# A change to a kernel

A Trainium2 kernel in Tile for eight cores. Each change is traced through the code before it is run; then its result is given, and at the end why.

## The inputs

From the reference program:

~~~python
kernel_name = 'mk_adj_preln_d1_adj_r2_899ddf'
_drawn_inputs = setup_float32
def setup_float32(seed: int=0):
    np.random.seed(seed)
    _w = jnp.asarray
    def _rec_inputs():
        import jax
        import jax.numpy as jnp
        _gk = jax.random.key(0)
        x = 7.22e-05 + 1 * jax.random.normal(jax.random.fold_in(_gk, 1), (4096, 512), jnp.float32)
        _a = jax.random.bernoulli(jax.random.fold_in(_gk, 2), 0.000976562, (4096, 4096))
        _af = _a.astype(jnp.float32)
        adj = _af
        return (x, adj)
    x, adj = _rec_inputs()
    def _L0_gnn_setup():
        import jax, jax.numpy as jnp
        import numpy as np
        N = 4096
        D = 512
        key = jax.random.key(0)
        ks = jax.random.split(key, 13)
        w_scale = 1.0 / np.sqrt(D)
        inp = {'query': jax.random.normal(ks[0], (N, D), dtype=jnp.float32), 'key': jax.random.normal(ks[1], (N, D), dtype=jnp.float32), 'value': jax.random.normal(ks[2], (N, D), dtype=jnp.float32), 'adj_matrix': jax.random.randint(ks[3], (N, N), 0, 2).astype(jnp.float32), 'Wq': jax.random.normal(ks[4], (D, D), dtype=jnp.float32) * w_scale, 'bq': jax.random.normal(ks[5], (D,), dtype=jnp.float32) * 0.01, 'Wk': jax.random.normal(ks[6], (D, D), dtype=jnp.float32) * w_scale, 'bk': jax.random.normal(ks[7], (D,), dtype=jnp.float32) * 0.01, 'Wv': jax.random.normal(ks[8], (D, D), dtype=jnp.float32) * w_scale, 'bv': jax.random.normal(ks[9], (D,), dtype=jnp.float32) * 0.01, 'Wm': jax.random.normal(ks[10], (D, D), dtype=jnp.float32) * w_scale, 'bm': jax.random.normal(ks[11], (D,), dtype=jnp.float32) * 0.01}
        return inp
    _L0_gnn_all = _L0_gnn_setup()
    _L0_gnn_in = {k: v for k, v in _L0_gnn_all.items() if k in ('key', 'value', 'Wq', 'bq', 'Wk', 'bk', 'Wv', 'bv', 'Wm', 'bm')}
    del _L0_gnn_all
    return {'x': x, 'adj': adj, 'L0_gnn_key': _L0_gnn_in['key'], 'L0_gnn_value': _L0_gnn_in['value'], 'L0_gnn_Wq': _L0_gnn_in['Wq'], 'L0_gnn_bq': _L0_gnn_in['bq'], 'L0_gnn_Wk': _L0_gnn_in['Wk'], 'L0_gnn_bk': _L0_gnn_in['bk'], 'L0_gnn_Wv': _L0_gnn_in['Wv'], 'L0_gnn_bv': _L0_gnn_in['bv'], 'L0_gnn_Wm': _L0_gnn_in['Wm'], 'L0_gnn_bm': _L0_gnn_in['bm']}
def setup_float32(seed=0):
    import zlib
    import numpy as np
    out = dict(_drawn_inputs(seed))
    spreads = {}
    factors = {'L0_gnn_bq': 45.838, 'L0_gnn_bk': 64.0, 'L0_gnn_bv': 6.794, 'L0_gnn_bm': 6.348}
    for name, (base, spread) in spreads.items():
        noise = np.random.default_rng([zlib.crc32(name.encode()), seed]).standard_normal(out[name].shape)
        drawn = base * np.exp(spread * noise) if base else spread * noise
        out[name] = jnp.asarray(drawn.astype(out[name].dtype))
    for name, factor in factors.items():
        out[name] = (out[name] * factor).astype(out[name].dtype)
    return out
def setup_inputs():
    return {k: jnp.asarray(v).astype(jnp.bfloat16) for k, v in setup_float32(0).items()}
~~~

## The kernel

This version passes the check below.

~~~python
import contextlib
import ml_dtypes
import numpy as np
import concourse.bass as bass
from concourse import mybir
CORES = ("core_a", "core_b", "hbm")
def input_shard_spec():
    return {
        "x": (CORES, None),
        "adj": (CORES, None),
        "L0_gnn_Wv": (None, ("core_a", "core_b")),
        "L0_gnn_Wm": ("hbm", None),
    }
def kernel(tc, ins, outs):
    nc = tc.nc
    bf = mybir.dt.bfloat16
    f32 = mybir.dt.float32
    ALU = mybir.AluOpType
    ACT = mybir.ActivationFunctionType
    ENG = mybir.EngineType
    P = 128
    N, D = 4096, 512
    NB = 4
    DC = D // P
    W = 1024
    NJ = N // W
    MC = N // P
    H = 256
    DOWN, UP = 1e-9, 1e9
    QS = DOWN / 64.0
    TINY = 1e-5 * DOWN
    u16 = mybir.dt.uint16
    out = outs[0]
    x, adj = ins["x"], ins["adj"]
    key, value = ins["L0_gnn_key"], ins["L0_gnn_value"]
    Wq, bq = ins["L0_gnn_Wq"], ins["L0_gnn_bq"]
    Wk, bk = ins["L0_gnn_Wk"], ins["L0_gnn_bk"]
    Wv, bv = ins["L0_gnn_Wv"], ins["L0_gnn_bv"]
    Wm, bm = ins["L0_gnn_Wm"], ins["L0_gnn_bm"]
    eye = nc.inline_tensor(np.eye(P, dtype=ml_dtypes.bfloat16), name="eye")
    ALL = {ENG.PE, ENG.SP, ENG.Pool, ENG.DVE, ENG.Activation}
    with contextlib.ExitStack() as st:
        const = st.enter_context(tc.sbuf_pool(name="const", bufs=1))
        work = st.enter_context(tc.sbuf_pool(name="work", bufs=2))
        zpool = st.enter_context(tc.sbuf_pool(name="zpool", bufs=3))
        ps_s = st.enter_context(tc.psum_pool(name="ps_s", bufs=1))
        ps_u = st.enter_context(tc.psum_pool(name="ps_u", bufs=2))
        ps_m = st.enter_context(tc.psum_pool(name="ps_m", bufs=2))
        st.enter_context(tc.manual_schedule(engines=ALL))
        def ctile(shape, dt, name, tag=None):
            return const.tile(shape, dt, name=name, tag=tag or name)
        turn = [0]
        def two_banks(shape):
            turn[0] ^= 1
            return ps_s.tile(shape, f32, name=f"ps{turn[0]}")
        x_sb = ctile([P, NB, D], bf, "x_sb")
        xr = x[:, :].rearrange("(b p) d -> p b d", p=P)
        Wq_sb = ctile([P, DC, D], bf, "Wq_sb")
        Wk_sb = ctile([P, DC, D], bf, "Wk_sb")
        Wqr = Wq[:, :].rearrange("(c p) d -> p c d", p=P)
        Wkr = Wk[:, :].rearrange("(c p) d -> p c d", p=P)
        nc.sync.dma_start(out=Wq_sb[:, 0:2, :], in_=Wqr[:, 0:2, :])
        nc.scalar.dma_start(out=Wk_sb[:, 0:2, :], in_=Wkr[:, 0:2, :])
        nc.sync.dma_start(out=x_sb[:, 0:2, :], in_=xr[:, 0:2, :])
        for c in (2, 3):
            nc.scalar.dma_start(out=Wk_sb[:, c, :], in_=Wkr[:, c, :])
            nc.sync.dma_start(out=Wq_sb[:, c, :], in_=Wqr[:, c, :])
        ident = ctile([P, P], bf, "ident")
        nc.gpsimd.dma_start(out=ident[:], in_=eye[:, :])
        bcol = [ctile([P, DC], bf, f"bcol{i}") for i in range(3)]
        bm_bc = ctile([P, D], bf, "bm_bc")
        def load_bias(i, t):
            with nc.allow_non_contiguous_dma(reason="bias columns"):
                nc.gpsimd.dma_start(out=bcol[i][:], in_=t[:].rearrange("(c p) -> p c", p=P))
        load_bias(0, bq)
        load_bias(1, bk)
        keyT = [ctile([P, DC, W], bf, f"keyT{j}") for j in range(NJ)]
        adj_sb = [ctile([P, N], bf, f"adj{b}") for b in range(NB)]
        def load_key(i):
            nc.sync.dma_start_transpose(out=keyT[i // 2][:, :, (i % 2) * 512:(i % 2 + 1) * 512],
                                        in_=key[i * 512:(i + 1) * 512, :])
        def load_adj(b, j):
            js = slice(j * W, (j + 1) * W)
            nc.sync.dma_start(out=adj_sb[b][:, js], in_=adj[b * P:(b + 1) * P, js])
        nc.sync.dma_start(out=x_sb[:, 2:4, :], in_=xr[:, 2:4, :])
        for j in range(NJ):
            load_key(2 * j)
            if j:
                load_adj(0, j)
            load_key(2 * j + 1)
            if not j:
                load_adj(0, j)
            load_adj(1, j)
            if j == 1:
                load_adj(2, 0)
        val = [ctile([P, 8, D], bf, f"val{j}") for j in range(4)]
        WmT = ctile([P, DC, H], bf, "WmT")
        Wv_sb = ctile([P, DC, P], bf, "Wv_sb")
        def load_val(j, eng=nc.sync):
            eng.dma_start(out=val[j][:], in_=value[j * W:(j + 1) * W, :].rearrange("(c p) d -> p c d", p=P))
        nc.sync.dma_start_transpose(out=WmT[:], in_=Wm[:, :])
        nc.sync.dma_start(out=Wv_sb[:], in_=Wv[:, :].rearrange("(c p) d -> p c d", p=P))
        nc.sync.dma_start(out=adj_sb[2][:, W:], in_=adj[2 * P:3 * P, W:])
        load_val(0)
        warm = ctile([P, 512], bf, "warm")
        nc.vector.memset(warm[:], 0.0)
        eps = ctile([P, 1], f32, "eps")
        nc.vector.memset(eps[:], 1e-5)
        for i in range(9):
            pw = ps_u.tile([P, 512], f32, name="pu")
            nc.tensor.matmul(pw[:], warm[:, 0:P], warm[:], start=True, stop=True)
        stats = ctile([P, NB, 6], f32, "stats")
        mv = ctile([P, NB, 2], f32, "mv")
        rstd = ctile([P, NB], f32, "rstd")
        nmr = ctile([P, NB], f32, "nmr")
        hT = ctile([P, DC, D], bf, "hT")
        def norm_stats(h2):
            bs = slice(2 * h2, 2 * h2 + 2)
            for b in (2 * h2, 2 * h2 + 1):
                nc.vector.bn_stats(out=stats[:, b, :], in_=x_sb[:, b, :])
            for b in (2 * h2, 2 * h2 + 1):
                nc.vector.bn_aggr(out=mv[:, b, :], in_=stats[:, b, :])
            nc.scalar.activation(rstd[:, bs], mv[:, bs, 1], ACT.Sqrt, bias=eps[:])
        def norm_apply(h2):
            bs = slice(2 * h2, 2 * h2 + 2)
            nc.vector.reciprocal(rstd[:, bs], rstd[:, bs])
            nc.vector.scalar_tensor_tensor(out=nmr[:, bs], in0=mv[:, bs, 0], scalar=-1.0, in1=rstd[:, bs],
                                           op0=ALU.mult, op1=ALU.mult)
            hs = []
            for b in (2 * h2, 2 * h2 + 1):
                h = work.tile([P, D], bf, name="h")
                nc.scalar.activation(h[:], x_sb[:, b, :], ACT.Relu, bias=nmr[:, b:b + 1], scale=rstd[:, b:b + 1])
                hs.append(h)
            return hs
        def flip(b, h, copy):
            pt = ps_m.tile([P, D], bf, name="pt")
            for c in range(DC):
                nc.tensor.transpose(pt[:, c * P:(c + 1) * P], h[:, c * P:(c + 1) * P], ident[:])
            copy(hT[:, :, b * P:(b + 1) * P], pt[:].rearrange("p (c n) -> p c n", c=DC))
        norm_stats(0)
        h01 = norm_apply(0)
        A = ctile([P, DC, D], bf, "A", "A")
        pa = [two_banks([P, 2, D]) for _ in range(2)]
        def a_part(c, d):
            nc.tensor.matmul(pa[d // 2][:, d % 2, :], Wq_sb[:, c, d * P:(d + 1) * P], Wk_sb[:, c, :],
                             start=c == 0, stop=c == DC - 1)
        for c in (0, 1):
            for d in range(DC):
                a_part(c, d)
        bq_bc = ctile([P, DC, P], bf, "bq_bc")
        nc.vector.tensor_copy(bq_bc[:], bcol[0][:, :].unsqueeze(2).to_broadcast([P, DC, P]))
        for d in range(DC):
            a_part(2, d)
        for d in range(DC):
            a_part(3, d)
            if d % 2 == 1:
                nc.vector.tensor_copy(A[:, d - 1, :], pa[d // 2][:, 0, :])
                nc.scalar.copy(A[:, d, :], pa[d // 2][:, 1, :])
        flip(0, h01[0], nc.vector.tensor_copy)
        flip(1, h01[1], nc.scalar.copy)
        pc = ps_m.tile([P, 12], f32, name="pt")
        for d in range(DC):
            for c in range(DC):
                nc.tensor.matmul(pc[:, d:d + 1], Wk_sb[:, c, d * P:(d + 1) * P], bcol[0][:, c:c + 1], start=c == 0, stop=c == DC - 1)
        for d in range(DC):
            for c in range(DC):
                nc.tensor.matmul(pc[:, 4 + d:5 + d], Wq_sb[:, c, d * P:(d + 1) * P], bcol[1][:, c:c + 1], start=c == 0, stop=c == DC - 1)
        for c in range(DC):
            nc.tensor.matmul(pc[:, 8:9], bq_bc[:, c, :], bcol[1][:, c:c + 1], start=c == 0, stop=c == DC - 1)
        bqk = ctile([P, 9], f32, "bqk")
        nc.vector.tensor_scalar(bqk[:], pc[:, 0:9], QS, None, op0=ALU.mult)
        wcol = ctile([P, DC], bf, "wcol")
        nc.vector.tensor_copy(wcol[:], pc[:, 4:8])
        qkT = ctile([P, DC, D], bf, "qkT")
        cst = ctile([P, NB], f32, "cst")
        def query(h2, dve):
            ns = slice(h2 * 2 * P, (h2 + 1) * 2 * P)
            pb = ps_m.tile([P, 2], f32, name="pt")
            for b in (0, 1):
                for c in range(DC):
                    nc.tensor.matmul(pb[:, b:b + 1], hT[:, c, ns.start + b * P:ns.start + (b + 1) * P], wcol[:, c:c + 1],
                                     start=c == 0, stop=c == DC - 1)
            nc.scalar.activation(cst[:, 2 * h2:2 * h2 + 2], pb[:], ACT.Identity, bias=bqk[:, 8:9], scale=QS)
            pq = [(ps_m if d % 2 else ps_u).tile([P, 2 * P], f32, name="pt" if d % 2 else "pu") for d in range(DC)]
            for d in range(DC):
                for c in range(DC):
                    nc.tensor.matmul(pq[d][:], A[:, c, d * P:(d + 1) * P], hT[:, c, ns], start=c == 0, stop=c == DC - 1)
                if dve and d % 2 == 0:
                    nc.vector.tensor_scalar(qkT[:, d, ns], pq[d][:], QS, bqk[:, d:d + 1], op0=ALU.mult, op1=ALU.add)
                else:
                    nc.scalar.activation(qkT[:, d, ns], pq[d][:], ACT.Identity, bias=bqk[:, d:d + 1], scale=QS)
        zb = [None] * NB
        mx = ctile([P, NB, NJ], f32, "mx")
        nm = ctile([P, NB], bf, "nm")
        sm = ctile([P, NB, NJ], f32, "sm")
        rinv = ctile([P, NB], f32, "rinv")
        def scores(b, j, how=None, between=None):
            if j == 0:
                zb[b] = zpool.tile([P, N], bf, name="zb") if b < 3 else ctile([P, N], bf, "z3", "keyT0")
            ps = two_banks([P, W])
            for half in range(2):
                hs = slice(half * 512, (half + 1) * 512)
                for c in range(DC):
                    nc.tensor.matmul(ps[:, hs], qkT[:, c, b * P:(b + 1) * P], keyT[j][:, c, hs],
                                     start=c == 0, stop=c == DC - 1)
            if between:
                between()
            js = slice(j * W, (j + 1) * W)
            s = work.tile([P, W], bf, name="s", bufs=5)
            if how == "dve":
                nc.vector.scalar_tensor_tensor(out=s[:], in0=ps[:], scalar=cst[:, b:b + 1], in1=adj_sb[b][:, js],
                                               op0=ALU.add, op1=ALU.mult)
            else:
                nc.scalar.activation(s[:], ps[:], ACT.Identity, bias=cst[:, b:b + 1])
                eng = nc.gpsimd if how == "pool" else nc.vector
                eng.tensor_tensor(out=s[:], in0=s[:], in1=adj_sb[b][:, js], op=ALU.mult)
            pending.append((b, j, s))
            advance()
        pending = []
        halves = []
        def advance(lag=1):
            new = None
            if len(pending) > lag:
                b, j, t = pending.pop(0)
                m = work.tile([P, W], bf, name="m", bufs=3)
                nc.vector.tensor_scalar(m[:].bitcast(u16), t[:].bitcast(u16), 0x7FFF, None, op0=ALU.bitwise_and)
                new = (b, j, t, m)
            if halves:
                masked()
            if new:
                nc.vector.tensor_scalar(new[3][:], new[3][:], TINY, None, op0=ALU.is_lt)
                halves.append(new)
        def masked():
            b, j, t, m = halves.pop(0)
            js = slice(j * W, (j + 1) * W)
            nc.vector.tensor_tensor_reduce(out=zb[b][:, js], in0=t[:], in1=m[:], scale=UP,
                                           scalar=-3e38 if j == 0 else mx[:, b, j - 1:j],
                                           op0=ALU.subtract, op1=ALU.max, accum_out=mx[:, b, j:j + 1])
            if j == NJ - 1:
                nc.vector.tensor_scalar(nm[:, b:b + 1], mx[:, b, NJ - 1:NJ], -1.0, None, op0=ALU.mult)
        probs_T = [ctile([P, MC, P], bf, f"PT{i}") for i in range(NB)]
        def expo(b, j):
            js = slice(j * W, (j + 1) * W)
            nc.scalar.activation(zb[b][:, js], zb[b][:, js], ACT.Exp, bias=nm[:, b:b + 1], accum_out=sm[:, b, j:j + 1])
            nc.sync.dma_start_transpose(out=probs_T[b][:, j * 8:(j + 1) * 8, :], in_=zb[b][:, js])
        def norm_sum(b):
            nc.vector.reduce_sum(rinv[:, b:b + 1], sm[:, b, :], axis=mybir.AxisListType.X)
            nc.vector.reciprocal(rinv[:, b:b + 1], rinv[:, b:b + 1])
        norm_stats(1)
        query(0, True)
        h23 = norm_apply(1)
        scores(0, 0)
        def flips():
            flip(2, h23[0], nc.scalar.copy)
            flip(3, h23[1], nc.scalar.copy)
        scores(1, 0, "pool", flips)
        load_bias(2, bv)
        nc.gpsimd.dma_start(out=bm_bc[:], in_=bm[:].partition_broadcast(P))
        scores(0, 1)
        query(1, False)
        scores(1, 1, "pool")
        scores(2, 0, "pool")
        scores(0, 2)
        spare = ctile([P, 1], f32, "spare")
        nc.scalar.activation(spare[:], eps[:], ACT.Exp)
        scores(1, 2, "pool")
        scores(0, 3)
        advance(0)
        scores(1, 3)
        advance(0)
        advance(0)
        share = ctile([P, H + 2], bf, "share")
        shares = ctile([P, 8, H + 2], bf, "shares", "adj0")
        pb = ps_m.tile([P, H], f32, name="pt")
        for c in range(DC):
            nc.tensor.matmul(pb[:], Wv_sb[:, c, :], WmT[:, c, :], start=c == 0, stop=c == DC - 1)
        nc.scalar.copy(share[:, 0:H], pb[:])
        pb = ps_m.tile([P, 2], f32, name="pt")
        for k in range(2):
            for c in range(DC):
                nc.tensor.matmul(pb[:, k:k + 1], WmT[:, c, k * P:(k + 1) * P], bcol[2][:, c:c + 1], start=c == 0, stop=c == DC - 1)
        nc.scalar.copy(share[:, H:], pb[:])
        with tc.collective(replica_groups=[list(range(8))], shared_outs=[shares[:]], sems=1) as cc:
            inc = cc.remote_dma_broadcast_einops(shares[:], share[:], remote_sem=cc.sems[0], repeat="R p f -> S p R f")
            cc.wait_inc(cc.sems[0], inc, acquire=[shares[:]])
        nc.gpsimd.dma_start(out=adj_sb[3][:], in_=adj[3 * P:4 * P, :])
        scores(2, 1, "pool")
        expo(0, 0)
        expo(0, 1)
        scores(2, 2, "dve")
        expo(0, 2)
        scores(2, 3, "pool")
        expo(0, 3)
        load_val(1)
        load_val(2)
        load_val(3)
        expo(1, 0)
        scores(3, 0, "pool")
        expo(1, 1)
        scores(3, 1, "dve")
        expo(1, 2)
        scores(3, 2, "pool")
        expo(1, 3)
        scores(3, 3, "dve")
        expo(2, 0)
        advance(0)
        advance(0)
        expo(2, 1)
        expo(2, 2)
        expo(2, 3)
        for j in range(NJ):
            expo(3, j)
        every = [ctile([P, 8, D], bf, f"every{b}", f"adj{b + 1}") for b in range(3)]
        last = ctile([P, 8, D], bf, "last", "keyT1")
        outr = out[:, :].rearrange("(r b p) f -> b p r f", r=8, p=P)
        outl = out[:, :].rearrange("(r b p) f -> b p r f", r=8, p=64)
        def attend_first(b):
            uT = work.tile([P, DC, P], bf, name="uT128")
            pu = [ps_u.tile([P, P], f32, name="pu") for _ in range(2)] + [ps_m.tile([P, P], f32, name="pt") for _ in range(2)]
            for m in range(MC):
                for i in range(DC):
                    nc.tensor.matmul(pu[i][:], val[m // 8][:, m % 8, i * P:(i + 1) * P], probs_T[b][:, m, :],
                                     start=m == 0, stop=m == MC - 1)
            for i in range(DC):
                nc.vector.tensor_copy(uT[:, i, :], pu[i][:])
            return uT
        def attend(b, n0, n, engines, after=()):
            uT = work.tile([P, DC, n], bf, name=f"uT{n}")
            for i in range(DC):
                pu = ps_u.tile([P, n], f32, name="pu")
                for m in range(MC):
                    nc.tensor.matmul(pu[:], val[m // 8][:, m % 8, i * P:(i + 1) * P], probs_T[b][:, m, n0:n0 + n],
                                     start=m == 0, stop=m == MC - 1)
                if engines[i] == "v":
                    nc.vector.tensor_copy(uT[:, i, :], pu[:])
                else:
                    nc.scalar.copy(uT[:, i, :], pu[:])
                if i < len(after) and after[i]:
                    after[i]()
            return uT
        def rows(b, p0, n, uT, n0):
            po = ps_m.tile([P, 2, H], f32, name="pt")[p0:p0 + n]
            for c in range(DC):
                nc.tensor.matmul(po, uT[:, c, n0:n0 + n], shares[:, 2 * c:2 * c + 2, 0:H], start=c == 0, stop=c == DC - 1)
            mine = work.tile([P, D], bf, name="mine")[p0:p0 + n]
            nc.vector.scalar_tensor_tensor(out=mine, in0=po.rearrange("p a f -> p (a f)"), scalar=rinv[p0:p0 + n, b:b + 1],
                                           in1=xb[p0:p0 + n, b, :], op0=ALU.mult, op1=ALU.add)
            return mine
        xb = ctile([P, NB, D], bf, "xb", "A")
        brow = ctile([P, D], f32, "brow", "Wq_sb")
        col_bc = ctile([P, 2, 2, P], bf, "col_bc", "bq_bc")
        nc.gpsimd.tensor_copy(col_bc[:], shares[:, 0:2, H:].unsqueeze(3).to_broadcast([P, 2, 2, P]))
        uT0 = attend_first(0)
        pb = ps_m.tile([P, D], f32, name="pt")
        for k in range(4):
            nc.tensor.matmul(pb[:, k * P:(k + 1) * P], col_bc[:, k // 2, k % 2, :], ident[:], start=True, stop=True)
        nc.vector.tensor_tensor(out=brow[:], in0=pb[:], in1=bm_bc[:], op=ALU.add)
        for b in range(NB):
            nc.gpsimd.tensor_tensor(out=xb[:, b, :], in0=x_sb[:, b, :], in1=brow[:], op=ALU.add)
        for b in range(NB):
            norm_sum(b)
        m0 = []
        uT1 = attend(1, 0, P, "ssss", (lambda: m0.append(rows(0, 0, P, uT0, 0)),))
        m0 = m0[0]
        with tc.collective(replica_groups=[list(range(8))], shared_outs=[e[:] for e in every + [last]], sems=5) as cc:
            def send(k, dst, mine):
                inc = cc.remote_dma_broadcast_einops(dst, mine, remote_sem=cc.sems[k], repeat="R p f -> S p R f")
                cc.wait_inc(cc.sems[k], inc, acquire=[dst])
            def out_block(b, m):
                send(b, every[b][:], m)
                nc.sync.dma_start(out=outr[b], in_=every[b][:])
            def out_rows(b, uT):
                out_block(b, rows(b, 0, P, uT, 0))
            def out_half(i, uT):
                m = rows(3, i * 64, 64, uT, 0)
                send(3 + i, last[i * 64:i * 64 + 64], m)
                nc.sync.dma_start(out=outl[6 + i], in_=last[i * 64:i * 64 + 64])
            out_block(0, m0)
            out_rows(1, uT1)
            uT2 = attend(2, 0, P, "ssss")
            uT3 = attend(3, 0, 64, "ssss", (lambda: out_rows(2, uT2),))
            uT4 = attend(3, 64, 64, "ssss", (lambda: out_half(0, uT3),))
            out_half(1, uT4)
~~~

## The check

Each version is built for the chip and then run in the instruction-level simulator with its race detector on. The run must end, and the outputs must be finite and agree with the reference within bounds. A version can fail by a data race, a semaphore race, a deadlock, NaN or inf, wrong values, a read of memory that it has not written, or a refusal by the build. The simulator fills memory that was never written with NaN and refuses most reads of bytes that still belong to an earlier tile. Tile gives a tile its slot at its first write; tiles of one tag take their slots in the order in which the code first writes them, while other ready work may be reordered; a deadlock over slots is found when the kernel is built. The race detector takes semaphore waits and drains, with what follows from them, as order. Queue order serves between TensorE's matmuls and transposes, except in the row-tile case below; on another engine it does not order a compute instruction's write after an earlier compute instruction's read, whatever the distance. It also counts as data races, when nothing orders them, two engines on one PSUM bank and 32-partition quadrant, reads included; two matmuls from different row tiles of one tiling mode into one bank and quadrant; and two Pool instructions in which different Q7 cores both read or both write the same 16 partitions, the cores being counted from each operand's start partition. A wait on an engine's compute instruction covers its earlier compute instructions. Most reads of SBUF or PSUM bytes last written under another tensor's name are refused, padding included.

## Change 1, to the kernel above

~~~diff
--- before.py
+++ after.py
@@ -8,6 +8,7 @@
     return {
         "x": (CORES, None),
         "adj": (CORES, None),
+        "L0_gnn_Wk": (None, CORES),
         "L0_gnn_Wv": (None, ("core_a", "core_b")),
         "L0_gnn_Wm": ("hbm", None),
     }
@@ -26,6 +27,8 @@
     NJ = N // W
     MC = N // P
     H = 256
+    E = D // 8
+    GROUPS = [list(range(8))]
     DOWN, UP = 1e-9, 1e9
     QS = DOWN / 64.0
     TINY = 1e-5 * DOWN
@@ -56,136 +59,149 @@
         x_sb = ctile([P, NB, D], bf, "x_sb")
         xr = x[:, :].rearrange("(b p) d -> p b d", p=P)
         Wq_sb = ctile([P, DC, D], bf, "Wq_sb")
-        Wk_sb = ctile([P, DC, D], bf, "Wk_sb")
+        Wk_sb = ctile([P, DC, E], bf, "Wk_sb")
         Wqr = Wq[:, :].rearrange("(c p) d -> p c d", p=P)
-        Wkr = Wk[:, :].rearrange("(c p) d -> p c d", p=P)
-        nc.sync.dma_start(out=Wq_sb[:, 0:2, :], in_=Wqr[:, 0:2, :])
-        nc.scalar.dma_start(out=Wk_sb[:, 0:2, :], in_=Wkr[:, 0:2, :])
-        nc.sync.dma_start(out=x_sb[:, 0:2, :], in_=xr[:, 0:2, :])
-        for c in (2, 3):
-            nc.scalar.dma_start(out=Wk_sb[:, c, :], in_=Wkr[:, c, :])
-            nc.sync.dma_start(out=Wq_sb[:, c, :], in_=Wqr[:, c, :])
-        ident = ctile([P, P], bf, "ident")
-        nc.gpsimd.dma_start(out=ident[:], in_=eye[:, :])
         bcol = [ctile([P, DC], bf, f"bcol{i}") for i in range(3)]
         bm_bc = ctile([P, D], bf, "bm_bc")
-        def load_bias(i, t):
+        ident = ctile([P, P], bf, "ident")
+        partA = ctile([P, DC + 1, E], bf, "partA")
+        A = ctile([P, DC + 1, 8, E], bf, "A")
+        warm = ctile([P, 512], bf, "warm")
+        eps = ctile([P, 1], f32, "eps")
+        def load_bias(i, t, eng=nc.gpsimd):
             with nc.allow_non_contiguous_dma(reason="bias columns"):
-                nc.gpsimd.dma_start(out=bcol[i][:], in_=t[:].rearrange("(c p) -> p c", p=P))
-        load_bias(0, bq)
-        load_bias(1, bk)
+                eng.dma_start(out=bcol[i][:], in_=t[:].rearrange("(c p) -> p c", p=P))
+        nc.sync.dma_start(out=x_sb[:, 0, :], in_=xr[:, 0, :])
+        nc.scalar.dma_start(out=Wk_sb[:], in_=Wk[:, :].rearrange("(c p) d -> p c d", p=P))
+        nc.sync.dma_start(out=Wq_sb[:, 0:2, :], in_=Wqr[:, 0:2, :])
+        load_bias(0, bq, nc.scalar)
+        nc.sync.dma_start(out=Wq_sb[:, 2:4, :], in_=Wqr[:, 2:4, :])
+        nc.sync.dma_start(out=x_sb[:, 1, :], in_=xr[:, 1, :])
+        nc.sync.dma_start(out=x_sb[:, 2:4, :], in_=xr[:, 2:4, :])
         keyT = [ctile([P, DC, W], bf, f"keyT{j}") for j in range(NJ)]
         adj_sb = [ctile([P, N], bf, f"adj{b}") for b in range(NB)]
         def load_key(i):
             nc.sync.dma_start_transpose(out=keyT[i // 2][:, :, (i % 2) * 512:(i % 2 + 1) * 512],
                                         in_=key[i * 512:(i + 1) * 512, :])
-        def load_adj(b, j):
+        def load_adj(b, j, eng=nc.sync):
             js = slice(j * W, (j + 1) * W)
-            nc.sync.dma_start(out=adj_sb[b][:, js], in_=adj[b * P:(b + 1) * P, js])
-        nc.sync.dma_start(out=x_sb[:, 2:4, :], in_=xr[:, 2:4, :])
+            eng.dma_start(out=adj_sb[b][:, js], in_=adj[b * P:(b + 1) * P, js])
+        val = [ctile([P, 8, D], bf, f"val{j}") for j in range(4)]
+        WmT = ctile([P, DC, H], bf, "WmT")
+        Wv_sb = ctile([P, DC, P], bf, "Wv_sb")
+        def load_val(j, eng=nc.sync):
+            eng.dma_start(out=val[j][:], in_=value[j * W:(j + 1) * W, :].rearrange("(c p) d -> p c d", p=P))
+        nc.vector.memset(warm[:], 0.0)
+        nc.vector.memset(eps[:], 1e-5)
+        nc.vector.memset(partA[:, DC, :], 0.0)
+        def heat(n):
+            for i in range(n):
+                pw = ps_u.tile([P, 512], f32, name="pu")
+                nc.tensor.matmul(pw[:], warm[:, 0:P], warm[:], start=True, stop=True)
+        stats = ctile([P, NB, 6], f32, "stats")
+        mv = ctile([P, NB, 2], f32, "mv")
+        rstd = ctile([P, NB], f32, "rstd")
+        nmr = ctile([P, NB], f32, "nmr")
+        hT = ctile([P, DC, D], bf, "hT")
+        def norm(bs):
+            n = slice(bs[0], bs[-1] + 1)
+            for b in bs:
+                nc.vector.bn_stats(out=stats[:, b, :], in_=x_sb[:, b, :])
+            for b in bs:
+                nc.vector.bn_aggr(out=mv[:, b, :], in_=stats[:, b, :])
+            nc.scalar.activation(rstd[:, n], mv[:, n, 1], ACT.Sqrt, bias=eps[:])
+            nc.vector.reciprocal(rstd[:, n], rstd[:, n])
+            nc.vector.scalar_tensor_tensor(out=nmr[:, n], in0=mv[:, n, 0], scalar=-1.0, in1=rstd[:, n],
+                                           op0=ALU.mult, op1=ALU.mult)
+            hs = []
+            for b in bs:
+                h = work.tile([P, D], bf, name="h", bufs=4)
+                nc.vector.tensor_scalar(h[:], x_sb[:, b, :], rstd[:, b:b + 1], nmr[:, b:b + 1], op0=ALU.mult, op1=ALU.add)
+                hs.append(h)
+            return hs
+        def flip(b, h, dve):
+            pt = ps_m.tile([P, D], bf, name="pt")
+            for c in range(DC):
+                nc.tensor.transpose(pt[:, c * P:(c + 1) * P], h[:, c * P:(c + 1) * P], ident[:])
+            to, at = hT[:, :, b * P:(b + 1) * P], pt[:].rearrange("p (c n) -> p c n", c=DC)
+            if dve:
+                nc.vector.tensor_scalar(to, at, 0.0, None, op0=ALU.max)
+            else:
+                nc.scalar.activation(to, at, ACT.Relu)
+        with tc.collective(replica_groups=GROUPS, shared_outs=[A[:]], sems=1) as cc:
+            nc.gpsimd.dma_start(out=ident[:], in_=eye[:, :])
+            load_bias(1, bk)
+            heat(9)
+            h0 = norm([0])
+            pa = [two_banks([P, 2, D]) for _ in range(2)]
+            pc = ps_m.tile([P, 12], f32, name="pt")
+            for half in range(2):
+                for d in range(DC):
+                    for c in (2 * half, 2 * half + 1):
+                        nc.tensor.matmul(pa[d // 2][:, d % 2, 0:E], Wq_sb[:, c, d * P:(d + 1) * P], Wk_sb[:, c, :],
+                                         start=c == 0, stop=c == DC - 1)
+                if half == 0:
+                    for k in range(2):
+                        for c in range(DC):
+                            nc.tensor.matmul(pc[k * E:(k + 1) * E, 0:1], Wk_sb[:, c, :], bcol[0][:, c:c + 1],
+                                             start=c == 0, stop=c == DC - 1)
+                    nc.scalar.copy(partA[:, DC, 0:1], pc[:, 0:1])
+            nc.vector.tensor_copy(partA[:, 0:2, :], pa[0][:, :, 0:E])
+            nc.scalar.copy(partA[:, 2:4, :], pa[1][:, :, 0:E])
+            inc = cc.remote_dma_broadcast_einops(A[:], partA[:], remote_sem=cc.sems[0], repeat="R p c e -> S p c R e")
+            cc.wait_inc(cc.sems[0], inc, acquire=[A[:]])
+        load_adj(0, 0, nc.scalar)
+        load_adj(1, 0, nc.scalar)
+        bq_bc = ctile([P, DC, P], bf, "bq_bc")
+        nc.gpsimd.tensor_copy(bq_bc[:], bcol[0][:, :].unsqueeze(2).to_broadcast([P, DC, P]))
+        h1 = norm([1])
+        heat(3)
+        flip(0, h0[0], True)
+        flip(1, h1[0], False)
+        pc = ps_u.tile([P, 8], f32, name="pu")
+        for d in range(DC):
+            for c in range(DC):
+                nc.tensor.matmul(pc[:, d:d + 1], Wq_sb[:, c, d * P:(d + 1) * P], bcol[1][:, c:c + 1], start=c == 0, stop=c == DC - 1)
+        for c in range(DC):
+            nc.tensor.matmul(pc[:, 4:5], bq_bc[:, c, :], bcol[1][:, c:c + 1], start=c == 0, stop=c == DC - 1)
+        wcol = ctile([P, DC], bf, "wcol")
+        nc.vector.tensor_copy(wcol[:], pc[:, 0:4])
+        bqk = ctile([P, DC + 1], f32, "bqk")
+        nc.vector.tensor_scalar(bqk[:, DC:], pc[:, 4:5], QS, None, op0=ALU.mult)
+        h23 = norm([2, 3])
+        heat(3)
+        for k in range(2):
+            ks = slice(k * E, (k + 1) * E)
+            nc.vector.tensor_scalar(bqk[ks, 0:DC], A[ks, DC, k::2, 0], QS, None, op0=ALU.mult)
         for j in range(NJ):
             load_key(2 * j)
             if j:
                 load_adj(0, j)
             load_key(2 * j + 1)
-            if not j:
-                load_adj(0, j)
-            load_adj(1, j)
-            if j == 1:
+            if j:
+                load_adj(1, j)
+            if j == 2:
                 load_adj(2, 0)
-        val = [ctile([P, 8, D], bf, f"val{j}") for j in range(4)]
-        WmT = ctile([P, DC, H], bf, "WmT")
-        Wv_sb = ctile([P, DC, P], bf, "Wv_sb")
-        def load_val(j, eng=nc.sync):
-            eng.dma_start(out=val[j][:], in_=value[j * W:(j + 1) * W, :].rearrange("(c p) d -> p c d", p=P))
+        load_adj(2, 1)
         nc.sync.dma_start_transpose(out=WmT[:], in_=Wm[:, :])
         nc.sync.dma_start(out=Wv_sb[:], in_=Wv[:, :].rearrange("(c p) d -> p c d", p=P))
-        nc.sync.dma_start(out=adj_sb[2][:, W:], in_=adj[2 * P:3 * P, W:])
+        nc.sync.dma_start(out=adj_sb[2][:, 2 * W:], in_=adj[2 * P:3 * P, 2 * W:])
         load_val(0)
-        warm = ctile([P, 512], bf, "warm")
-        nc.vector.memset(warm[:], 0.0)
-        eps = ctile([P, 1], f32, "eps")
-        nc.vector.memset(eps[:], 1e-5)
-        for i in range(9):
-            pw = ps_u.tile([P, 512], f32, name="pu")
-            nc.tensor.matmul(pw[:], warm[:, 0:P], warm[:], start=True, stop=True)
-        stats = ctile([P, NB, 6], f32, "stats")
-        mv = ctile([P, NB, 2], f32, "mv")
-        rstd = ctile([P, NB], f32, "rstd")
-        nmr = ctile([P, NB], f32, "nmr")
-        hT = ctile([P, DC, D], bf, "hT")
-        def norm_stats(h2):
-            bs = slice(2 * h2, 2 * h2 + 2)
-            for b in (2 * h2, 2 * h2 + 1):
-                nc.vector.bn_stats(out=stats[:, b, :], in_=x_sb[:, b, :])
-            for b in (2 * h2, 2 * h2 + 1):
-                nc.vector.bn_aggr(out=mv[:, b, :], in_=stats[:, b, :])
-            nc.scalar.activation(rstd[:, bs], mv[:, bs, 1], ACT.Sqrt, bias=eps[:])
-        def norm_apply(h2):
-            bs = slice(2 * h2, 2 * h2 + 2)
-            nc.vector.reciprocal(rstd[:, bs], rstd[:, bs])
-            nc.vector.scalar_tensor_tensor(out=nmr[:, bs], in0=mv[:, bs, 0], scalar=-1.0, in1=rstd[:, bs],
-                                           op0=ALU.mult, op1=ALU.mult)
-            hs = []
-            for b in (2 * h2, 2 * h2 + 1):
-                h = work.tile([P, D], bf, name="h")
-                nc.scalar.activation(h[:], x_sb[:, b, :], ACT.Relu, bias=nmr[:, b:b + 1], scale=rstd[:, b:b + 1])
-                hs.append(h)
-            return hs
-        def flip(b, h, copy):
-            pt = ps_m.tile([P, D], bf, name="pt")
-            for c in range(DC):
-                nc.tensor.transpose(pt[:, c * P:(c + 1) * P], h[:, c * P:(c + 1) * P], ident[:])
-            copy(hT[:, :, b * P:(b + 1) * P], pt[:].rearrange("p (c n) -> p c n", c=DC))
-        norm_stats(0)
-        h01 = norm_apply(0)
-        A = ctile([P, DC, D], bf, "A", "A")
-        pa = [two_banks([P, 2, D]) for _ in range(2)]
-        def a_part(c, d):
-            nc.tensor.matmul(pa[d // 2][:, d % 2, :], Wq_sb[:, c, d * P:(d + 1) * P], Wk_sb[:, c, :],
-                             start=c == 0, stop=c == DC - 1)
-        for c in (0, 1):
-            for d in range(DC):
-                a_part(c, d)
-        bq_bc = ctile([P, DC, P], bf, "bq_bc")
-        nc.vector.tensor_copy(bq_bc[:], bcol[0][:, :].unsqueeze(2).to_broadcast([P, DC, P]))
-        for d in range(DC):
-            a_part(2, d)
-        for d in range(DC):
-            a_part(3, d)
-            if d % 2 == 1:
-                nc.vector.tensor_copy(A[:, d - 1, :], pa[d // 2][:, 0, :])
-                nc.scalar.copy(A[:, d, :], pa[d // 2][:, 1, :])
-        flip(0, h01[0], nc.vector.tensor_copy)
-        flip(1, h01[1], nc.scalar.copy)
-        pc = ps_m.tile([P, 12], f32, name="pt")
-        for d in range(DC):
-            for c in range(DC):
-                nc.tensor.matmul(pc[:, d:d + 1], Wk_sb[:, c, d * P:(d + 1) * P], bcol[0][:, c:c + 1], start=c == 0, stop=c == DC - 1)
-        for d in range(DC):
-            for c in range(DC):
-                nc.tensor.matmul(pc[:, 4 + d:5 + d], Wq_sb[:, c, d * P:(d + 1) * P], bcol[1][:, c:c + 1], start=c == 0, stop=c == DC - 1)
-        for c in range(DC):
-            nc.tensor.matmul(pc[:, 8:9], bq_bc[:, c, :], bcol[1][:, c:c + 1], start=c == 0, stop=c == DC - 1)
-        bqk = ctile([P, 9], f32, "bqk")
-        nc.vector.tensor_scalar(bqk[:], pc[:, 0:9], QS, None, op0=ALU.mult)
-        wcol = ctile([P, DC], bf, "wcol")
-        nc.vector.tensor_copy(wcol[:], pc[:, 4:8])
         qkT = ctile([P, DC, D], bf, "qkT")
         cst = ctile([P, NB], f32, "cst")
-        def query(h2, dve):
+        def query(h2):
             ns = slice(h2 * 2 * P, (h2 + 1) * 2 * P)
             pb = ps_m.tile([P, 2], f32, name="pt")
             for b in (0, 1):
                 for c in range(DC):
                     nc.tensor.matmul(pb[:, b:b + 1], hT[:, c, ns.start + b * P:ns.start + (b + 1) * P], wcol[:, c:c + 1],
                                      start=c == 0, stop=c == DC - 1)
-            nc.scalar.activation(cst[:, 2 * h2:2 * h2 + 2], pb[:], ACT.Identity, bias=bqk[:, 8:9], scale=QS)
+            nc.scalar.activation(cst[:, 2 * h2:2 * h2 + 2], pb[:], ACT.Identity, bias=bqk[:, DC:], scale=QS)
             pq = [(ps_m if d % 2 else ps_u).tile([P, 2 * P], f32, name="pt" if d % 2 else "pu") for d in range(DC)]
             for d in range(DC):
                 for c in range(DC):
-                    nc.tensor.matmul(pq[d][:], A[:, c, d * P:(d + 1) * P], hT[:, c, ns], start=c == 0, stop=c == DC - 1)
-                if dve and d % 2 == 0:
+                    nc.tensor.matmul(pq[d][:], A[:, c, 2 * d:2 * d + 2, :].rearrange("p r e -> p (r e)"), hT[:, c, ns], start=c == 0, stop=c == DC - 1)
+                if d % 2 == 0:
                     nc.vector.tensor_scalar(qkT[:, d, ns], pq[d][:], QS, bqk[:, d:d + 1], op0=ALU.mult, op1=ALU.add)
                 else:
                     nc.scalar.activation(qkT[:, d, ns], pq[d][:], ACT.Identity, bias=bqk[:, d:d + 1], scale=QS)
@@ -194,17 +210,19 @@
         nm = ctile([P, NB], bf, "nm")
         sm = ctile([P, NB, NJ], f32, "sm")
         rinv = ctile([P, NB], f32, "rinv")
-        def scores(b, j, how=None, between=None):
+        def bank_half(ps, b, j, half):
+            hs = slice(half * 512, (half + 1) * 512)
+            for c in range(DC):
+                nc.tensor.matmul(ps[:, hs], qkT[:, c, b * P:(b + 1) * P], keyT[j][:, c, hs],
+                                 start=c == 0, stop=c == DC - 1)
+        def scores(b, j, how=None):
+            ps = two_banks([P, W])
+            bank_half(ps, b, j, 0)
+            bank_half(ps, b, j, 1)
+            masks(b, j, ps, how)
+        def masks(b, j, ps, how=None):
             if j == 0:
                 zb[b] = zpool.tile([P, N], bf, name="zb") if b < 3 else ctile([P, N], bf, "z3", "keyT0")
-            ps = two_banks([P, W])
-            for half in range(2):
-                hs = slice(half * 512, (half + 1) * 512)
-                for c in range(DC):
-                    nc.tensor.matmul(ps[:, hs], qkT[:, c, b * P:(b + 1) * P], keyT[j][:, c, hs],
-                                     start=c == 0, stop=c == DC - 1)
-            if between:
-                between()
             js = slice(j * W, (j + 1) * W)
             s = work.tile([P, W], bf, name="s", bufs=5)
             if how == "dve":
@@ -246,24 +264,26 @@
         def norm_sum(b):
             nc.vector.reduce_sum(rinv[:, b:b + 1], sm[:, b, :], axis=mybir.AxisListType.X)
             nc.vector.reciprocal(rinv[:, b:b + 1], rinv[:, b:b + 1])
-        norm_stats(1)
-        query(0, True)
-        h23 = norm_apply(1)
-        scores(0, 0)
-        def flips():
-            flip(2, h23[0], nc.scalar.copy)
-            flip(3, h23[1], nc.scalar.copy)
-        scores(1, 0, "pool", flips)
+        query(0)
+        flip(2, h23[0], True)
+        flip(3, h23[1], False)
+        query(1)
+        spare = ctile([P, 1], f32, "spare")
+        nc.scalar.activation(spare[:], eps[:], ACT.Exp)
+        pair = [two_banks([P, W]) for _ in range(2)]
+        for half in range(2):
+            for b in range(2):
+                bank_half(pair[b], b, 0, half)
+        masks(0, 0, pair[0])
+        masks(1, 0, pair[1], "pool")
         load_bias(2, bv)
         nc.gpsimd.dma_start(out=bm_bc[:], in_=bm[:].partition_broadcast(P))
         scores(0, 1)
-        query(1, False)
         scores(1, 1, "pool")
-        scores(2, 0, "pool")
         scores(0, 2)
-        spare = ctile([P, 1], f32, "spare")
-        nc.scalar.activation(spare[:], eps[:], ACT.Exp)
         scores(1, 2, "pool")
+        scores(2, 0)
+        scores(2, 1, "pool")
         scores(0, 3)
         advance(0)
         scores(1, 3)
@@ -280,24 +300,23 @@
             for c in range(DC):
                 nc.tensor.matmul(pb[:, k:k + 1], WmT[:, c, k * P:(k + 1) * P], bcol[2][:, c:c + 1], start=c == 0, stop=c == DC - 1)
         nc.scalar.copy(share[:, H:], pb[:])
-        with tc.collective(replica_groups=[list(range(8))], shared_outs=[shares[:]], sems=1) as cc:
+        with tc.collective(replica_groups=GROUPS, shared_outs=[shares[:]], sems=1) as cc:
             inc = cc.remote_dma_broadcast_einops(shares[:], share[:], remote_sem=cc.sems[0], repeat="R p f -> S p R f")
             cc.wait_inc(cc.sems[0], inc, acquire=[shares[:]])
         nc.gpsimd.dma_start(out=adj_sb[3][:], in_=adj[3 * P:4 * P, :])
-        scores(2, 1, "pool")
+        scores(2, 2, "pool")
         expo(0, 0)
         expo(0, 1)
-        scores(2, 2, "dve")
+        scores(2, 3, "dve")
         expo(0, 2)
-        scores(2, 3, "pool")
         expo(0, 3)
+        scores(3, 0, "pool")
         load_val(1)
         load_val(2)
         load_val(3)
         expo(1, 0)
-        scores(3, 0, "pool")
+        scores(3, 1, "dve")
         expo(1, 1)
-        scores(3, 1, "dve")
         expo(1, 2)
         scores(3, 2, "pool")
         expo(1, 3)
@@ -362,7 +381,7 @@
         m0 = []
         uT1 = attend(1, 0, P, "ssss", (lambda: m0.append(rows(0, 0, P, uT0, 0)),))
         m0 = m0[0]
-        with tc.collective(replica_groups=[list(range(8))], shared_outs=[e[:] for e in every + [last]], sems=5) as cc:
+        with tc.collective(replica_groups=GROUPS, shared_outs=[e[:] for e in every + [last]], sems=5) as cc:
             def send(k, dst, mine):
                 inc = cc.remote_dma_broadcast_einops(dst, mine, remote_sem=cc.sems[k], repeat="R p f -> S p R f")
                 cc.wait_inc(cc.sems[k], inc, acquire=[dst])
~~~

### Trace

**1. Hunks, in order.**
- `input_shard_spec`: `L0_gnn_Wk` is split by columns over eight cores; constants `E = 64` and `GROUPS`.
- Prologue: `Wk_sb` shrinks to [P,4,64]; `partA` [P,5,64] is new and `A` grows to [P,5,8,64]; loads change order, and two go to the scalar queue.
- `norm` replaces two helpers, with tag `h` at four slots; `flip` now applies the Relu.
- A first collective, with one semaphore, gathers `A`. PSUM `ps1`, `ps0`, `pt` and `pu` are touched.
- `bq_bc` moves to Pool; `pc` and `bqk` change shape and columns, and `wcol` is copied from other columns of `pc`.
- Key transposes move after the collective; the adjacency loads are split anew.
- `query` reads `A` in rank pairs; `scores` splits into `bank_half` and `masks`.
- The order of scores, flips, queries and `expo` calls changes.

**2. Do the gathered columns have the right layout?** Core r holds Wk columns 64r..64r+63. For d=0, `pa[0][:, 0, 0:E]` accumulates `Wq_sb[:, c, 0:128]` against `Wk_sb[:, c, :]` for c=0..3. That gives rows 0..127 of A over the core's 64 columns. For d=3 it is `pa[1][:, 1, 0:E]`. The copies put d=0,1 in `partA[:, 0:2, :]` and d=2,3 in `partA[:, 2:4, :]`. The pattern `"R p c e -> S p c R e"` places them at `A[p, c, R, e]`, which is column 64R+e. In `query`, `A[:, c, 2*d:2*d+2, :]` is columns 128d..128d+127, contiguous, so the merge to `(r e)` is one run of 128. The shapes and values agree with the old `A[:, c, d*P:(d+1)*P]`.

**3. Accumulation across the interleaving.** With half=0, each d runs c=0,1; with half=1, c=2,3. Between them `pc` opens groups. `pa` tiles are 4096 bytes, so `d % 2` selects a 2 KiB bank: four groups, four banks. `pc` sits in a bank of `ps_m`. No `start` clears another open group's bits, and this matches the zero-region rule of the Trainium skill's PSUM page.

**4. The bias row.** `pc[k*E:(k+1)*E, 0:1]` is written for k=0 at partitions 0..63 and for k=1 at 64..127, both from the 64-wide `Wk_sb`. K is 128 in both, so the row tile is the same and the column tiles differ. The zero regions are quadrants 0-1 and quadrants 2-3. `rows(3, 64, ...)` writes the same 64-partition position. `pc[:, 0:1]` is then full, and `nc.scalar.copy(partA[:, DC, 0:1], ...)` reads only that column.

Are the other 63 columns of that row unwritten when sent? `nc.vector.memset(partA[:, DC, :], 0.0)` fills them, and Tile orders the overlapping scalar write after it.

On the receiving side, `A[ks, DC, k::2, 0]` takes ranks k, k+2, k+4, k+6. Rank 2d+k at partition 64k+e holds column 128d+64k+e, which belongs at partition 64k+e of column d in `bqk`. For d=3, k=1 it is rank 7. Source and target both have shape [64,4] and both start at partition 0 or 64. Column DC is written by a separate `tensor_scalar` from `pc[:, 4:5]`, so every `bqk` byte has a writer. The value now passes through bf16 once, but `qkT` is stored in bf16 anyway and `QS` only scales it, so the added error is of the same order.

**5. The first collective and waiting.** The send reads `partA`, whose writers are the DVE memset, the DVE copy and two ACT copies, all issued earlier. Those depend only on the loads, `norm([0])` and the PE groups. Does anything before the send need `A`? The first reader is `bqk[ks, 0:DC]`, after `cc.wait_inc(..., acquire=[A[:]])`. No instruction ahead of the send waits on it, so no cycle arises. `cc.sems[0]` has one increment and one wait in this block. How the builder clears it is not printed.

Key transposes are issued in code after this block, and Tile serialises transposes against remote sends.

**6. PSUM slots on PE.** `pa` takes `ps1` and `ps0`. `pc` takes `pt` slot 0, flip(0) slot 1, and flip(1) slot 0 after the scalar copy. The second `pc` is a `pu` tile; its readers, `wcol` and `bqk[:, DC:]`, are DVE instructions issued before `heat(3)` reuses the bank. In `query(0)`, `pb` and d=1 occupy both `pt` slots, and d=3 waits for the `cst` read, which waits only on finished matmuls. flip(2) waits for a `pt` reader earlier on ACT. `pair` takes `ps1` and `ps0`, as the alternation gives, and each bank half is a separate group. ACT and DVE read different tiles, so no bank is shared at one time; slot reuse waits for the release.

**7. `norm` and `flip`.** `norm([0])` uses slices 0:1; `norm([2,3])` uses 2:4. The two pointer scalars `rstd` and `nmr` are both f32, as the VectorE rule wants. Four `h` tiles meet four slots, so none is reused. Relu after the transpose equals Relu before it. `hT` columns 256..511 are written after `query(0)` is issued, and that query reads 0..255 only; `query(1)` follows both flips.

**8. The pending pipeline.** Numbering the masks: 1 (0,0), 2 (1,0), 3 (0,1), 4 (1,1), 5 (0,2), 6 (1,2), 7 (2,0), 8 (2,1), 9 (0,3), 10 (1,3). At 9, item 8 is popped and 7 is masked. `advance(0)` then pops 9 and masks 8. At 10 the list has length one, so only 9 is masked. The two following calls pop and mask 10. So `nm` for b=0 and 1 exists before `expo(0,0)`.

Next come 11 (2,2), 12 (2,3), 13 (3,0), 14 (3,1), 15 (3,2) and 16 (3,3). Item 12 is masked inside call 14, which gives `nm` for b=2 before `expo(2,0)`. The two last calls mask 15 and 16, before `expo(3, j)`. Within each b, j rises, so `mx[:, b, j-1:j]` is always written. At most three `s` tiles live against five slots, and two `m` against three.

**9. Reused tags.** `z3` shares `keyT0`: its first write is masking item 13, in call 15, after the (3,0) matmuls on PE, the last readers. `shares` shares `adj0`, whose last reader is masks(0,3), issued before. `xb` (4096 bytes) shares tag `A` (now 5120) and is fully written before `rows` reads it; the last `A` read is `query(1)`. `col_bc` and `brow` follow the last reads of `bq_bc` and `Wq_sb`. Nobody else takes `Wk_sb`.

**10. Loads and space.** adj0 and adj1: column block 0 on scalar, blocks 1..3 in the loop. adj2: 0 at j=2, 1 after the loop, then 2048 onward. All are covered. Space per partition: `Wk_sb` −3584, `A` +1024, `partA` +640, `h` +2048, `bqk` less. Growth is about 100 bytes or nil. `bcol[0]` is loaded on scalar under the non-contiguous allowance.

**11. Weighing.** No fault was found. The riskiest new access is the strided read `A[ks, DC, k::2, 0]` of remotely written bytes; `cc.wait_inc(cc.sems[0], inc, acquire=[A[:]])` closes it. What remains is unseen collective behaviour of the builder. The forecast is a pass.

Verdict before the run: it passes the check (chance of passing: 84 in 100).

### Result

The version passed the check.

## Why change 1 passed

A near version read memory that it had not written, or went out of bounds:

~~~text
concourse.bass_interp.WorkerFailure: Worker process crashed during simulation: 1 (exit code 1), 2 (exit code 1), 3 (exit code 1), 4 (exit code 1), 5 (exit code 1), 6 (exit code 1), 7 (exit code 1), 8 (exit code 1)
Worker 1 raised RuntimeError: Attempt to read data for sbuf tensor nm_313 (id: 47) accessed memory that's uninitialized
(The other workers' errors are in this exception's `raised`, and on stderr.)
~~~

From that version to this one:

~~~diff
--- before.py
+++ after.py
@@ -286,5 +286,8 @@
         scores(2, 1, "pool")
         scores(0, 3)
-        scores(1, 3, "pool")
+        advance(0)
+        scores(1, 3)
+        advance(0)
+        advance(0)
         share = ctile([P, H + 2], bf, "share")
         shares = ctile([P, 8, H + 2], bf, "shares", "adj0")
@@ -302,17 +305,17 @@
             cc.wait_inc(cc.sems[0], inc, acquire=[shares[:]])
         nc.gpsimd.dma_start(out=adj_sb[3][:], in_=adj[3 * P:4 * P, :])
+        scores(2, 2, "pool")
         expo(0, 0)
         expo(0, 1)
-        scores(2, 2, "dve")
+        scores(2, 3, "dve")
         expo(0, 2)
-        scores(2, 3, "pool")
         expo(0, 3)
+        scores(3, 0, "pool")
         load_val(1)
         load_val(2)
         load_val(3)
         expo(1, 0)
-        scores(3, 0, "pool")
+        scores(3, 1, "dve")
         expo(1, 1)
-        scores(3, 1, "dve")
         expo(1, 2)
         scores(3, 2, "pool")
~~~

The place most easily broken is the order of `nm` against its reader. `nm[:, b:b + 1]` is written only in `masked()` at `j == NJ - 1`, two calls behind `scores`, and `expo` reads it as the bias of its activation.

In this version `scores(0, 3)` pops item 8 and masks 7. The `advance(0)` after it pops 9, (0,3), and masks 8. `scores(1, 3)` pops nothing and masks 9, which writes `nm` for b=0. The next two `advance(0)` calls pop and mask 10, which writes it for b=1. Only then comes `expo(0, 0)`.

In the near version call 10 pops 9 and masks 8, and `expo(0, 0)` follows with no `advance` call between, item 9 still unmasked. The message names uninitialized `nm_313` but no instruction. The reader is likely the activation in `expo(0, 0)`, the first to read `nm`.

The rule comes from the code and the message: a read issued in the program before any write finds no producer for Tile to order it after.

By count, either differing place covers b=0. `scores(2, 2, "pool")` ahead of `expo(0, 0)` would alone pop 10 and mask 9 (not run). The base kernel had the same `advance(0)` calls and `scores(2, 1, "pool")` there.

On a chip. No chip run of this version is shown, and a pass in the simulator leaves that open.

The trace in hindsight. The forecast was right. Step 8 decided it: its count of pops and masks puts `nm` for b=0 and 1 ahead of `expo(0,0)`, and the recount agrees, up to item 12 in call 14 and items 15 and 16 in the last two calls. Step 11 ranked the strided read of `A` as riskiest; the near run instead failed on `nm`.

Step 6 is false in saying the `cst` read "waits only on finished matmuls": that activation also takes `bias=bqk[:, DC:]`, a DVE write issued earlier, so no cycle follows.

Step 5 left the clearing of `cc.sems[0]` open as unprinted; the pass settles it for the simulator only.

To carry over. When calls that feed a lagged pipeline such as `advance` are reordered or removed, count pops and masks up to each reader, and check that the last-block write of `nm` comes before the first `expo` of that block row.
